# A change to a kernel

A Trainium2 kernel in raw Bass. Each change is traced through the code before it is run; then its result is given, and at the end why.

## The inputs

The reference program's inputs, by name, type and shape:

~~~text
x: float32 [32, 64, 1024]
itok_B_8_3872: int32 [32]
L0_cond_log_dt: float32 [64]
L0_cond_C: float32 [64, 64, 2]
L0_cond_log_A_real: float32 [64, 64]
L0_cond_A_imag: float32 [64, 64]
L0_cond_D: float32 [64]
L0_ffn_W: float32 [1024, 1024]
L0_ffn_b: float32 [1024]
L0_ffn_A: float32 [64, 1024]
L0_ffn_B: float32 [1024, 64]
L0_ffn_gate_w: float32 [4, 1024]
L0_ffn_gate_b: float32 [4]
~~~

## The kernel

This version passes the check below. Parts that the changes do not touch are left out, as marked.

~~~python
import math
from contextlib import ExitStack
import numpy as np
import concourse.bass as bass
from concourse import mybir
from concourse.alu_op_type import AluOpType as ALU
F32 = mybir.dt.float32
F32R = mybir.dt.float32r
F16 = mybir.dt.float16
BF16 = mybir.dt.bfloat16
I32 = mybir.dt.int32
ACT = mybir.ActivationFunctionType
AX = mybir.AxisListType
P = 128
BATCH, FEATURES, LENGTH = 32, 64, 1024
WAVES = 64
BLOCKS = LENGTH // P
HT = P // BATCH
TILES = FEATURES // HT
HG = 8
GROUPS = FEATURES // HG
QUADS = HG // HT
STEP = 32
RANKS = (8, 16, 32, 64)
RMAX = RANKS[-1]
COLS = LENGTH + RMAX + len(RANKS)
# ... lines 27 to 34 stand in the diff
LN2_LO = math.log(2.0) - LN2_HI
PI2_HI = 6.28125
PI2_MID = float(np.round((2 * math.pi - PI2_HI) * 2**20) / 2**20)
PI2_LO = 2 * math.pi - PI2_HI - PI2_MID
TURN = float(np.nextafter(np.float32(2 * math.pi), np.float32(0)))
EXPONENT_BITS = 0x7F800000
def later(t, n):
    return not isinstance(t, int) or t >= n
def known(n, below):
    return not isinstance(n, int) or 0 <= n < below
def uses(t, u):
    return (t - u) * 8 + 16
def build(nc, x_rows, x_cols, lengths, rates, coefs, skip, weights, bias, lora_b, gate_b, scratch, out):
    with ExitStack() as ctx:
        def sb(name, shape, dt=F32):
# ... lines 50 to 56 stand in the diff
        quarter = sb("quarter", [P, 1])
        quarter_rad = sb("quarter_rad", [P, 1])
        quarter_all = sb("quarter_all", [P, 1])
        twice_sign = sb("twice_sign", [P, 1])
        rate = sb("rate", [P, 4, FEATURES])
        coef = sb("coef", [P, 2, FEATURES])
        skip_q = sb("skip_q", [P, TILES])
# ... lines 64 to 66 left out
        pos_i = sb("pos_i", [P, BLOCKS], I32)
        pos_f = sb("pos_f", [P, BLOCKS])
        mask = sb("mask", [P, BLOCKS, BATCH])
        bias_all = sb("bias_all", [P, LENGTH])
        gate_bias = sb("gate_bias", [P, len(RANKS)])
        ex = {n: sb("ex_" + n, [P, 2, FEATURES]) for n in ("k", "r", "p", "e")}
        ex_bits = sb("ex_bits", [P, 2, FEATURES], I32)
        decay = sb("decay", [P, 2, FEATURES])
        theta = sb("theta", [P, 2, FEATURES])
# ... lines 76 to 85 stand in the diff
        kern = sb("kern", [P, QUADS, STEP])
        k_sizes = sb("k_sizes", [P, FEATURES], BF16)
        k_bound = sb("k_bound", [P, FEATURES])
        k_pow = sb("k_pow", [P, TILES])
# ... lines 90 to 96 stand in the diff
        b_lo = sb("b_lo", [P, LENGTH], F32R)
        xc = sb("xc", [P, 2, HT, BLOCKS, BATCH])
        x_hi = sb("x_hi", [P, 2, HT, BLOCKS * BATCH], F16)
        x_lo = sb("x_lo", [P, 2, HT, BLOCKS * BATCH], F16)
# ... lines 101 to 105 left out
        toep = sb("toep", [P, 2, 2, HT, LENGTH], F16)
        y = sb("y", [P, BLOCKS, HT, BATCH])
        y_hi = sb("y_hi", [P, 2, BLOCKS, P], F32R)
        y_lo = sb("y_lo", [P, 2, BLOCKS, P], F32R)
        res = sb("res", [P, 2, LENGTH])
        score = sb("score", [P, 4])
        best = sb("best", [P, 1])
        before = sb("before", [P, 8])
        open8 = sb("open8", [P, 8])
        z_open = sb("z_open", [P, 2, RMAX])
        z_parts = sb("z_parts", [P, P], F32R)
# ... lines 117 to 125 stand in the diff
        xr_in = [sem("xr_in0"), sem("xr_in1")]
# ... lines 127 to 133 stand in the diff
        pool_chain = sem("pool_chain")
        dve_chain = sem("dve_chain")
        rates_set = sem("rates_set")
# ... lines 137 to 139 left out
        phase_set = sem("phase_set")
        damp_set = sem("damp_set")
        whole_set = sem("whole_set")
# ... lines 143 to 156 stand in the diff
        y_set = sem("y_set")
        y_hi_set, y_lo_set = sem("y_hi_set"), sem("y_lo_set")
        lin_done = [sem(f"lin_done{c}") for c in range(3)]
# ... lines 160 to 164 left out
        res_set = sem("res_set")
        x_chain = sem("x_chain")
        unscale_set = sem("unscale_set")
        gate_chain = sem("gate_chain")
        block = ctx.enter_context(nc.Block())
        def bc(ap, axis, shape):
            return ap.unsqueeze(axis).broadcast_to(shape)
        def run_steps(eng, step):
            for t in range(2):
                step(t // 2, t, t % 2)
            with eng.Fori(1, TILES // 2 - 2) as i:
                for u in range(2):
                    step(i, i * 2 + u, u)
            for t in range(TILES - 4, TILES + 1):
                step(t // 2, t, t % 2)
        @block.sync
        def _(sp):
            def load_x(t, u):
                if later(t, 2):
                    sp.wait_ge(x_lo_set, t - 1)
# ... lines 185 to 197 stand in the diff
                sp.dma_start(toep[:, u].rearrange("p s h n -> p (s h) n"), src).then_inc(toep_in[u], 16)
            def store_kernels(g):
                at = [g * (QUADS * 2 * HT * KROW) + (j * KROW + P) for j in range(HT)]
                if not isinstance(g, int):
                    at = [sp.snap(a) for a in at]
                sp.wait_ge(k_split, g + 1)
# ... lines 204 to 279 stand in the diff
                if later(g, 1):
                    pool.wait_ge(k_summed, g)
                    pool.wait_ge(wave_set, g)
                for rates_of, table, done in ((decay, wave, damp_arg_set), (turns, phase, phase_set)):
                    if isinstance(g, int) and g == 0:
                        pool.wait_ge(rates_set if table is wave else turns_set, 1)
                    for s in range(2):
                        ins = pool.tensor_tensor(table[:, s], bc(rates_of[:, s, cols], 2, [P, HG, STEP]),
                                                 bc(ramp[:], 1, [P, HG, STEP]), ALU.mult)
                    ins.then_inc(done, 1)
            def split_y(t, u):
                pool.wait_ge(y_hi_set, t + 1)
                if later(t, 2):
                    pool.wait_ge(lin_done[1], t - 1)
                pool.tensor_tensor(y_lo[:, u], y[:].rearrange("p i h b -> p i (h b)"), y_hi[:, u].bitcast(F32),
                                   ALU.subtract).then_inc(y_lo_set, 1)
            def add_bias(t, u):
# ... lines 297 to 311 stand in the diff
                    multiply_ramp(i + 2)
                if known(t, TILES):
# ... lines 314 to 317 left out
        def _(act):
            def damp_waves(g):
                act.wait_ge(damp_arg_set, g + 1)
                act.activation(wave[:], wave[:], ACT.Exp).then_inc(damp_set, 1)
            def turn_waves(g):
                act.wait_ge(wrapped_set, g + 1)
                act.activation(phase[:], phase[:], ACT.Sin, bias=quarter_rad[:], scale=-TURN).then_inc(trig_set, 1)
            def split_x(t, u):
                act.wait_ge(x_scale_set, t + 1)
                if later(t, 2):
                    act.wait_ge(conv_done, 2 * t - 2)
                act.activation(x_hi[:, u], xc[:, u].rearrange("p h i b -> p h (i b)"), ACT.Copy,
# ... lines 330 to 337 stand in the diff
                    act.wait_ge(lin_done[1], t - 1)
                act.activation(y_hi[:, u], y[:].rearrange("p i h b -> p i (h b)"), ACT.Copy).then_inc(y_hi_set, 1)
            def split_z(t):
                act.wait_ge(z_turn_done, t + 1)
                if later(t, 1):
                    act.wait_ge(lin_done[1], t)
                act.activation(z_parts[:], z_turned[:, 0:P], ACT.Copy).then_inc(z_hi_set, 1)
            act.wait_ge(rates_set, 1)
            act.activation(sm["tanh"][:], decay[:, 0], ACT.Tanh, scale=0.5).then_inc(half_set, 1)
            damp_waves(0)
            act.wait_ge(turns_set, 1)
            act.activation(sm["sin"][:], turns[:, 0], ACT.Sin, scale=0.5 * TURN).then_inc(half_set, 1)
# ... lines 350 to 361 stand in the diff
                if known(t, TILES):
# ... lines 363 to 378 stand in the diff
                    pe.wait_ge(k_split, g)
                for q in range(QUADS):
                    mm = pe.matmul(k_sum[:, q], mode[:, HT * q:HT * q + HT], wave[:, 0, HT * q:HT * q + HT],
                                   start=True, stop=True)
                mm.then_inc(k_summed, 1)
            def sum_tops(t, u):
                pe.wait_ge(x_top_set, t + 1)
                pe.matmul(x_sum[:, u:u + 1], ones[:], x_top[:, u:u + 1], start=True, stop=True).then_inc(x_sum_done, 1)
            def convolve(t, u):
                if not isinstance(t, int) or t > 0:
# ... lines 389 to 395 stand in the diff
                        n = (BLOCKS - d) * BATCH
                        for part, x in ((0, x_hi), (0, x_lo), (1, x_hi)):
                            mm = pe.matmul(conv[h // 2][:, h % 2, d:BLOCKS], toep[:, u, part, h, d * P:(d + 1) * P],
                                           x[:, u, h, 0:n], start=(d == 0 and part == 0 and x is x_hi),
# ... lines 400 to 413 stand in the diff
                                           stop=(k == BLOCKS - 1 and first is y_lo))
# ... lines 415 to 426 stand in the diff
                    for rows, b in ((P, b_hi), (RMAX, b_lo)):
                        mm = pe.matmul(lin[c][:, 0:w], z_parts[0:rows], b[0:rows, c * CH:c * CH + w],
# ... lines 429 to 452 stand in the diff
            chained = [0]
# ... lines 454 to 503 stand in the diff
                dve.wait_ge(phase_set, g + 1)
                if later(g, 1):
                    dve.wait_ge(wrapped_set, g)
                dve.tensor_scalar(whole[:], phase[:], quarter[:], MAGIC, ALU.add, ALU.add).then_inc(whole_set, 1)
                dve.wait_ge(whole_set, g + 1)
                dve.scalar_tensor_tensor(out=phase[:], in0=whole[:], scalar=MAGIC, in1=phase[:],
                                         op0=ALU.subtract, op1=ALU.subtract).then_inc(wrapped_set, 1)
            def finish_waves(g):
                dve.wait_ge(damp_set, g + 1)
                dve.wait_ge(trig_set, g + 1)
                dve.tensor_tensor(wave[:], wave[:], phase[:], ALU.mult).then_inc(wave_set, 1)
            def weigh_waves(g):
                cols = slice(g * HG, g * HG + HG) if isinstance(g, int) else bass.ds(g * HG, HG)
                dve.wait_ge(wave_set, g + 1)
# ... lines 518 to 538 stand in the diff
                dve.wait_ge(kern_chain, 6 * g + 6)
                tt(k_parts[:, :, 1], kern[:], k_parts[:, :, 0], ALU.subtract).then_inc(k_split, 1)
            def top_x(t, u):
                dve.wait_ge(xc_in[u], uses(t, u))
                dve.tensor_reduce(x_top[:, u:u + 1], xc[:, u].rearrange("p h i b -> p (h i b)"), AX.X, ALU.max,
                                  apply_absolute_value=True).then_inc(x_top_set, 1)
            def scale_x(t, u):
                dve.wait_ge(x_sum_done, t + 1)
                dve.tensor_scalar(x_pow[:, u:u + 1], x_sum[:, u:u + 1], 2.0**-60, None, ALU.max).then_inc(x_chain, 1)
                dve.wait_ge(x_chain, 3 * t + 1)
                dve.tensor_scalar(x_pow[:, u:u + 1].bitcast(I32), x_pow[:, u:u + 1].bitcast(I32), EXPONENT_BITS, None,
                                  ALU.bitwise_and).then_inc(x_chain, 1)
                dve.wait_ge(x_chain, 3 * t + 2)
                dve.reciprocal(x_rec[:, u:u + 1], x_pow[:, u:u + 1]).then_inc(x_chain, 1)
                dve.wait_ge(x_chain, 3 * t + 3)
                dve.tensor_scalar(x_scale[:, u:u + 1], x_rec[:, u:u + 1], 2.0**14, None, ALU.mult)\
                    .then_inc(x_scale_set, 1)
            def split_x(t, u):
                dve.wait_ge(x_hi_set, t + 1)
                dve.scalar_tensor_tensor(
# ... lines 559 to 648 stand in the diff
                    stt(unscale[:, u:u + 1], x_pow[:, u:u + 1], 2.0**-28, k_pow[:, bass.ds(t, 1)], ALU.mult, ALU.mult)\
                        .then_inc(unscale_set, 1)
                    dve.wait_ge(unscale_set, t + 1)
                    if later(t, 1):
                        dve.wait_ge(y_lo_set, t)
                dve.wait_ge(conv_done, 2 * t + n + 1)
                for h in range(2):
                    ins = stt(y[:, :, 2 * n + h], conv[n][:, h], unscale[:, u:u + 1], mask[:], ALU.mult, ALU.mult)
                ins.then_inc(y_set, 1)
            def pick_rank(t):
                z = lin[2][:, Z0:Z0 + RMAX]
                dve.wait_ge(z_done, t + 1)
                tt(score[:], lin[2][:, Z0 + RMAX:Z0 + RMAX + 4], gate_bias[:], ALU.add).then_inc(gate_chain, 1)
# ... lines 662 to 664 left out
                tt(before[:, 2:4], score[:, 0:1].broadcast_to([P, 2]), score[:, 1:2].broadcast_to([P, 2]), ALU.max)\
                    .then_inc(gate_chain, 1)
                dve.wait_ge(gate_chain, 4 * t + 2)
                tt(before[:, 4:8], before[:, 2:3].broadcast_to([P, 4]), score[:, 2:3].broadcast_to([P, 4]), ALU.max)\
# ... lines 669 to 672 left out
                if later(t, 1):
                    dve.wait_ge(z_turn_done, t)
                for twice in range(2):
                    ins = tt(z_open[:, twice].rearrange("p (g c) -> p g c", g=8), z.rearrange("p (g c) -> p g c", g=8),
                             bc(open8[:], 2, [P, 8, 8]), ALU.mult)
                ins.then_inc(z_open_set, 1)
            def split_z(t):
                dve.wait_ge(z_hi_set, t + 1)
                tt(z_parts[RMAX:P], z_turned[RMAX:P, 0:P], z_parts[RMAX:P].bitcast(F32), ALU.subtract)\
                    .then_inc(z_lo_set, 1)
            def finish(t, u):
                dve.wait_ge(bias_set, t + 1)
                for c in (2, 0, 1):
                    w = Z0 if c == 2 else CH
                    dve.wait_ge(lin_done[c], t + 1)
# ... lines 688 to 695 stand in the diff
                    wrap_phases(i + 2)
# ... lines 697 to 710 stand in the diff
                    split_z(t - 1)
                    finish(t - 1, 1 - u)
            run_steps(dve, step)
def kernel(x, itok_B_8_3872, L0_cond_log_dt, L0_cond_C, L0_cond_log_A_real, L0_cond_A_imag, L0_cond_D,
# ... lines 715 to 720 left out
    x_rows = lay(x.transpose(1, 0, 2).reshape(TILES, P, LENGTH))
    x_cols = lay(x.reshape(BATCH, TILES, HT, BLOCKS, P)[..., ::-1].transpose(1, 4, 2, 3, 0))
    twice = lambda a: np.concatenate([a, a])
    log_dt = np.broadcast_to(np.asarray(L0_cond_log_dt), (WAVES, FEATURES))
    all_skip = np.broadcast_to(np.asarray(L0_cond_D), (WAVES, FEATURES))
    rates = lay(twice(np.stack([log_dt, np.asarray(L0_cond_log_A_real).T, np.asarray(L0_cond_A_imag).T, all_skip], 1)))
    coefs = lay(twice(np.asarray(L0_cond_C).transpose(1, 2, 0)))
    skip = lay(np.asarray(L0_cond_D).reshape(TILES, HT).T)
    weights = lay(np.concatenate([np.asarray(a) for a in (L0_ffn_W, L0_ffn_A, L0_ffn_gate_w)]).T
                  .reshape(BLOCKS, P, COLS))
    lora_b = lay(twice(np.asarray(L0_ffn_B).T))
    nc = bacc.Bacc("TRN2", target_bir_lowering=False, num_devices=1)
    arrays = {
        "x_rows": x_rows, "x_cols": x_cols, "lengths": lay(itok_B_8_3872), "rates": rates, "coefs": coefs,
        "skip": skip, "weights": weights, "bias": lay(L0_ffn_b), "lora_b": lora_b, "gate_b": lay(L0_ffn_gate_b),
# ... lines 736 to 742 left out
~~~

## The check

Each version is built for the chip and then run in the instruction-level simulator with its race detector on. The run must end, and the outputs must be finite and agree with the reference within bounds. A version can fail by a data race, a semaphore race, a deadlock, NaN or inf, wrong values, a read of memory that it has not written, or a refusal by the build. The simulator fills memory that was never written with NaN and refuses most reads of bytes that still belong to an earlier tile. The race detector takes semaphore waits and drains, with what follows from them, as order. Queue order serves between TensorE's matmuls and transposes, except in the row-tile case below; on another engine it does not order a compute instruction's write after an earlier compute instruction's read, whatever the distance. It also counts as data races, when nothing orders them, two engines on one PSUM bank and 32-partition quadrant, reads included; two matmuls from different row tiles of one tiling mode into one bank and quadrant; and two Pool instructions in which different Q7 cores both read or both write the same 16 partitions, the cores being counted from each operand's start partition. A wait on an engine's compute instruction covers its earlier compute instructions. Most reads of SBUF or PSUM bytes last written under another tensor's name are refused, padding included.

## Change 1, to the kernel above

~~~diff
--- before.py
+++ after.py
@@ -27,8 +27,8 @@
 CH = COLS // 3
 Z0 = LENGTH - 2 * CH
 KROW = P + LENGTH
-RAW = 4
-W_BEFORE_GROUP_1 = 6
+LENT = 4
+W_POOL = 6
 MAGIC = 12582912.0
 LOG2E = 1.0 / math.log(2.0)
 LN2_HI = 0.693359375
@@ -50,7 +50,6 @@
             return ctx.enter_context(nc.sbuf_tensor(name, shape, dt))
         def sem(name):
             return ctx.enter_context(nc.semaphore(name))
-        swap = sb("swap", [P, P])
         ident = sb("ident", [P, P])
         ramp_i = sb("ramp_i", [P, STEP], I32)
         ramp = sb("ramp", [P, STEP])
@@ -76,10 +75,12 @@
         turns = sb("turns", [P, 2, FEATURES])
         th_k = sb("th_k", [P, 2, FEATURES])
         sm = {n: sb("sm_" + n, [P, FEATURES]) for n in (
-            "tanh", "sin", "cos", "den", "em", "zre", "zim", "rabs2", "n1", "n2", "n3", "n4", "nre", "nim", "gre", "gim")}
+            "tanh", "sin", "cos", "den", "em", "zre", "zim", "ar2", "ai2", "rabs2", "cre_ar", "cre_ai", "cim_ar", "cim_ai",
+            "qre", "qim", "abs_skip", "n1", "n2", "n3", "n4", "gre", "gim")}
         phase = sb("phase", [P, 2, HG, STEP])
         whole = sb("whole", [P, 2, HG, STEP])
         wave = sb("wave", [P, 2, HG, STEP])
+        swapped = sb("swapped", [P, HG, STEP])
         mode_re = sb("mode_re", [P, HG, STEP])
         mode_im = sb("mode_im", [P, HG, STEP])
         mode = sb("mode", [P, HG, STEP])
@@ -90,7 +91,7 @@
         k_scale = sb("k_scale", [P, TILES])
         k_parts = sb("k_parts", [P, QUADS, 2, STEP], F16)
         zeros = sb("zeros", [P, P], F16)
-        w_raw = sb("w_raw", [P, RAW, COLS])
+        w_late = sb("w_late", [P, BLOCKS - LENT, COLS])
         w_hi = sb("w_hi", [P, BLOCKS, COLS], F32R)
         w_lo = sb("w_lo", [P, BLOCKS, COLS], F32R)
         b_hi = sb("b_hi", [P, LENGTH], F32R)
@@ -117,9 +118,11 @@
         conv = [ctx.enter_context(nc.psum_tensor(f"conv{n}", [P, 2, BLOCKS, BATCH], F32)) for n in range(2)]
         lin = [ctx.enter_context(nc.psum_tensor(f"lin{n}", [P, 512], F32)) for n in range(3)]
         z_turned = ctx.enter_context(nc.psum_tensor("z_turned", [P, 512], F32))
-        swapped = ctx.enter_context(nc.psum_tensor("swapped", [P, HG * STEP + 2], F32))
+        x_sum = ctx.enter_context(nc.psum_tensor("x_sum", [P, 2], F32))
         k_sum = ctx.enter_context(nc.psum_tensor("k_sum", [P, QUADS, HT, STEP], F32))
-        x_sum = swapped[:, HG * STEP:]
+        lent = toep[:].rearrange("p u s h n -> p u (s h n)").bitcast(F32)[:, :, 0:2 * COLS]\
+            .rearrange("p u (k c) -> p u k c", k=2)
+        w_raw = [lent[:, k // 2, k % 2] if k < LENT else w_late[:, k - LENT] for k in range(BLOCKS)] + [res[:, 1]]
         params_in, skip_in, len_in, bias_in = map(sem, ("params_in", "skip_in", "len_in", "bias_in"))
         w_in = [sem(f"w_in{k}") for k in range(0, BLOCKS + 1, 2)]
         xc_in = [sem("xc_in0"), sem("xc_in1")]
@@ -127,7 +130,7 @@
         toep_in = [sem("toep_in0"), sem("toep_in1")]
         stored = [sem("stored0"), sem("stored1")]
         pad_out = sem("pad_out")
-        toep_first = [sem(f"toep_first{h}") for h in range(HT)]
+        first = [sem(f"first{h}") for h in range(HT)]
         k_out = sem("k_out")
         consts_set = sem("consts_set")
         skip_zeroed = sem("skip_zeroed")
@@ -143,14 +146,16 @@
         wrapped_set = sem("wrapped_set")
         trig_set = sem("trig_set")
         wave_set = sem("wave_set")
-        swap_done = sem("swap_done")
+        swap_in = sem("swap_in")
         mode_chain = sem("mode_chain")
         mode_set = sem("mode_set")
         k_summed = sem("k_summed")
         kern_chain = sem("kern_chain")
         k_split = sem("k_split")
-        sizes_set, bound_done = sem("sizes_set"), sem("bound_done")
-        w_hi_set, w_lo_set = sem("w_hi_set"), sem("w_lo_set")
+        sizes_set, bound_done, bound_set = map(sem, ("sizes_set", "bound_done", "bound_set"))
+        w_hi_set = sem("w_hi_set")
+        w_lo_set = sem("w_lo_set")
+        w_lo_late_set = sem("w_lo_late_set")
         x_top_set, x_sum_done, x_scale_set, x_hi_set, x_lo_set = map(
             sem, ("x_top_set", "x_sum_done", "x_scale_set", "x_hi_set", "x_lo_set"))
         conv_done = sem("conv_done")
@@ -185,13 +190,15 @@
                 sp.dma_start(xc[:, u], x_cols[t]).then_inc(xc_in[u], 16)
             def load_res(t, u):
                 if isinstance(t, int) and t == 1:
-                    sp.wait_ge(w_lo_set, BLOCKS + 1)
+                    sp.wait_ge(w_lo_set, W_POOL + 1)
                 if later(t, 2):
                     sp.wait_ge(stored[u], uses(t - 2, u))
                 sp.dma_start(res[:, u], x_rows[t]).then_inc(xr_in[u], 16)
             def load_toep(t, u):
+                if isinstance(t, int) and t == 1:
+                    sp.wait_ge(w_lo_set, LENT)
                 if u == 0:
-                    sp.wait_ge(k_out, (t + 2) * (8 * HT))
+                    sp.wait_ge(k_out, t * (8 * HT))
                 if later(t, 2):
                     sp.wait_ge(conv_done, 2 * t - 2)
                 src = bass.AP(scratch.tensor, t * (HT * 2 * KROW) + 1, [[1, P], [KROW, 2 * HT], [1, LENGTH]])
@@ -204,76 +211,84 @@
                 for j in range(HT):
                     dst = bass.AP(scratch.tensor, at[j], [[STEP, STEP], [HT * KROW, 2 * QUADS], [1, STEP]])
                     src = k_parts[STEP * j:STEP * (j + 1)].rearrange("p q s c -> p (q s) c")
-                    sp.dma_start(dst, src).then_inc(k_out, 16)
+                    sp.dma_start(dst, src).then_inc(first[j] if isinstance(g, int) and g == 0 else k_out, 16)
+            def swap_waves(g):
+                sp.wait_ge(wave_set, g + 1)
+                sp.dma_start(swapped[0:WAVES], wave[WAVES:P, 1]).then_inc(swap_in, 16)
+                sp.dma_start(swapped[WAVES:P], wave[0:WAVES, 1]).then_inc(swap_in, 16)
             def store(t, u):
-                sp.wait_ge(res_set, 3 * t + 3)
-                sp.dma_start(out[t], res[:, u]).then_inc(stored[u], 16)
+                if isinstance(t, int) and t == TILES - 1:
+                    for n, c in enumerate((2, 0, 1)):
+                        w = Z0 if c == 2 else CH
+                        sp.wait_ge(res_set, 3 * t + 1 + n)
+                        sp.dma_start(out[t, :, c * CH:c * CH + w], res[:, u, c * CH:c * CH + w]).then_inc(stored[u], 16)
+                else:
+                    sp.wait_ge(res_set, 3 * t + 3)
+                    sp.dma_start(out[t], res[:, u]).then_inc(stored[u], 16)
             def load_w(k):
                 if k >= BLOCKS:
-                    sp.dma_start(res[:, 1], lora_b).then_inc(w_in[k // 2], 16)
+                    sp.dma_start(w_raw[k], lora_b).then_inc(w_in[k // 2], 16)
                 else:
-                    if k >= RAW:
-                        sp.wait_ge(w_lo_set, k + 2 - RAW)
-                    sp.dma_start(w_raw[:, k % RAW:k % RAW + 2], weights[k:k + 2].rearrange("k p c -> p k c"))\
-                        .then_inc(w_in[k // 2], 16)
+                    dst = lent[:, k // 2] if k < LENT else w_late[:, k - LENT:k - LENT + 2]
+                    sp.dma_start(dst, weights[k:k + 2].rearrange("k p c -> p k c")).then_inc(w_in[k // 2], 16)
             sp.dma_start(rate[:], rates).then_inc(params_in, 16)
             sp.dma_start(coef[:], coefs).then_inc(params_in, 16)
-            load_x(0, 0)
             load_w(0)
+            load_w(2)
             sp.wait_ge(skip_zeroed, 1)
             for j in range(HT):
                 sp.dma_start(skip_q[STEP * j:STEP * j + 1, :], skip[j:j + 1, :]).then_inc(skip_in, 16)
             sp.wait_ge(consts_set, 1)
             sp.dma_start(bass.AP(scratch.tensor, 0, [[KROW, 2 * FEATURES], [1, P]]), zeros[:]).then_inc(pad_out, 16)
-            load_w(2)
+            load_x(0, 0)
             load_w(4)
             load_x(1, 1)
             load_w(6)
+            load_w(BLOCKS)
             sp.dma_start(len_i[:], lengths.partition_broadcast(P)).then_inc(len_in, 16)
-            load_w(BLOCKS)
             sp.dma_start(bias_all[:], bias.partition_broadcast(P)).then_inc(bias_in, 16)
             sp.dma_start(gate_bias[:], gate_b.partition_broadcast(P)).then_inc(bias_in, 16)
+            swap_waves(0)
             store_kernels(0)
-            sp.wait_ge(k_out, 16 * HT)
+            sp.wait_ge(w_lo_set, 2)
             sp.wait_ge(pad_out, 16)
             for h in range(HT):
+                sp.wait_ge(first[h], 16)
                 src = bass.AP(scratch.tensor, h * KROW + 1, [[1, P], [HT * KROW, 2], [1, LENGTH]])
-                sp.dma_start(toep[:, 0, :, h], src).then_inc(toep_first[h], 16)
+                sp.dma_start(toep[:, 0, :, h], src).then_inc(first[h], 16)
+            load_toep(1, 1)
+            swap_waves(1)
             def step(i, t, u):
                 if known(t + 2, TILES):
                     load_x(t + 2, u)
-                if known(t + 1, TILES):
+                if known(t + 1, TILES) and later(t, 1):
                     load_toep(t + 1, 1 - u)
                 if known(t, TILES):
                     load_res(t, u)
                 if u == 0 and known(i + 1, GROUPS):
                     store_kernels(i + 1)
+                if u == 1 and known(i + 2, GROUPS):
+                    swap_waves(i + 2)
                 if later(t, 1):
                     store(t - 1, 1 - u)
             run_steps(sp, step)
             for u in range(2):
-                sp.wait_ge(stored[u], uses(TILES - 2 + u, u))
+                sp.wait_ge(stored[u], uses(TILES - 2 + u, u) + 32 * u)
         @block.gpsimd
         def _(pool):
             pool.memset(skip_q[:], 0.0).then_inc(skip_zeroed, 1)
             pool.iota(ramp_i[:], [[1, STEP]], base=0, channel_multiplier=0).then_inc(pool_chain, 1)
             pool.iota(pos_i[:], [[P, BLOCKS]], base=0, channel_multiplier=1).then_inc(pool_chain, 1)
-            pool.memset(swap[:], 0.0).then_inc(pool_chain, 1)
             pool.memset(ident[:], 0.0).then_inc(pool_chain, 1)
-            pool.wait_ge(pool_chain, 4)
+            pool.wait_ge(pool_chain, 3)
             pool.tensor_copy(ramp[:], ramp_i[:]).then_inc(pool_chain, 1)
             pool.tensor_copy(pos_f[:], pos_i[:]).then_inc(pool_chain, 1)
-            pool.affine_select(out=swap[:], in_=swap[:], compare_op=ALU.not_equal, fill=1.0, base=WAVES,
-                               pattern=[[-1, P]], channel_multiplier=1).then_inc(pool_chain, 1)
             pool.affine_select(out=ident[:], in_=ident[:], compare_op=ALU.not_equal, fill=1.0, base=0,
-                               pattern=[[-1, P]], channel_multiplier=1).then_inc(pool_chain, 1)
-            pool.wait_ge(pool_chain, 8)
-            pool.affine_select(out=swap[:], in_=swap[:], compare_op=ALU.not_equal, fill=-1.0, base=-WAVES,
                                pattern=[[-1, P]], channel_multiplier=1).then_inc(pool_chain, 1)
             pool.memset(zeros[:], 0.0).then_inc(pool_chain, 1)
             pool.memset(ones[:], 1.0).then_inc(pool_chain, 1)
             pool.memset(before[:, 0:1], -3.0e38).then_inc(pool_chain, 1)
-            pool.wait_ge(pool_chain, 12)
+            pool.wait_ge(pool_chain, 9)
             pool.engine_nop().then_inc(consts_set, 1)
             def multiply_ramp(g):
                 cols = slice(g * HG, g * HG + HG) if isinstance(g, int) else bass.ds(g * HG, HG)
@@ -297,15 +312,12 @@
                 pool.wait_ge(xr_in[u], uses(t, u))
                 pool.tensor_tensor(res[:, u], res[:, u], bias_all[:], ALU.add).then_inc(bias_set, 1)
             multiply_ramp(0)
-            for k in range(BLOCKS + 1):
-                if k == W_BEFORE_GROUP_1:
+            for n, k in enumerate((*range(W_POOL), BLOCKS)):
+                if k == 2:
                     multiply_ramp(1)
                 pool.wait_ge(w_hi_set, k + 1)
-                if k < BLOCKS:
-                    lo, raw, hi = w_lo[:, k], w_raw[:, k % RAW], w_hi[:, k]
-                else:
-                    lo, raw, hi = b_lo[:], res[:, 1], b_hi[:]
-                pool.tensor_tensor(lo, raw, hi.bitcast(F32), ALU.subtract).then_inc(w_lo_set, 1)
+                lo, hi = (w_lo[:, k], w_hi[:, k]) if k < BLOCKS else (b_lo[:], b_hi[:])
+                pool.tensor_tensor(lo, w_raw[k], hi.bitcast(F32), ALU.subtract).then_inc(w_lo_set, 1)
             pool.wait_ge(bias_in, 32)
             def step(i, t, u):
                 if u == 1 and known(i + 2, GROUPS):
@@ -330,8 +342,7 @@
                                scale=x_scale[:, u:u + 1]).then_inc(x_hi_set, 1)
             def split_w(k):
                 act.wait_ge(w_in[k // 2], 16)
-                hi, raw = (w_hi[:, k], w_raw[:, k % RAW]) if k < BLOCKS else (b_hi[:], res[:, 1])
-                act.activation(hi, raw, ACT.Copy).then_inc(w_hi_set, 1)
+                act.activation(w_hi[:, k] if k < BLOCKS else b_hi[:], w_raw[k], ACT.Copy).then_inc(w_hi_set, 1)
             def split_y(t, u):
                 act.wait_ge(y_set, 2 * t + 2)
                 if later(t, 2):
@@ -350,12 +361,15 @@
             act.activation(sm["cos"][:], turns[:, 0], ACT.Sin, bias=quarter_all[:], scale=0.5 * TURN)\
                 .then_inc(half_set, 1)
             turn_waves(0)
-            for k in range(BLOCKS + 1):
-                if k == W_BEFORE_GROUP_1:
-                    split_x(0, 0)
-                    damp_waves(1)
-                    turn_waves(1)
+            for k in range(6):
                 split_w(k)
+            split_x(0, 0)
+            damp_waves(1)
+            turn_waves(1)
+            split_w(6)
+            split_w(7)
+            split_x(1, 1)
+            split_w(BLOCKS)
             def step(i, t, u):
                 if u == 1 and known(i + 2, GROUPS):
                     damp_waves(i + 2)
@@ -363,16 +377,13 @@
                     split_y(t, u)
                 if u == 1 and known(i + 2, GROUPS):
                     turn_waves(i + 2)
-                if known(t + 1, TILES):
+                if known(t + 1, TILES) and later(t, 1):
                     split_x(t + 1, 1 - u)
                 if later(t, 1):
                     split_z(t - 1)
             run_steps(act, step)
         @block.tensor
         def _(pe):
-            def swap_waves(g):
-                pe.wait_ge(wave_set, g + 1)
-                pe.matmul(swapped[:, 0:HG * STEP], swap[:], wave[:, 1], start=True, stop=True).then_inc(swap_done, 1)
             def sum_waves(g):
                 pe.wait_ge(mode_set, g + 1)
                 if later(g, 1):
@@ -389,7 +400,7 @@
                     pe.wait_ge(toep_in[u], uses(t, u) - 16 * (1 - u))
                 for h in range(HT):
                     if isinstance(t, int) and t == 0:
-                        pe.wait_ge(toep_first[h], 16)
+                        pe.wait_ge(first[h], 32)
                     if h % 2 == 0 and later(t, 1):
                         pe.wait_ge(y_set, 2 * t - 1 + h // 2)
                     for d in range(BLOCKS):
@@ -400,14 +411,17 @@
                                            stop=(d == BLOCKS - 1 and part == 1))
                     if h % 2 == 1:
                         mm.then_inc(conv_done, 1)
-            def linear(t, u):
+            def linear(t, u, g=None):
                 pe.wait_ge(y_lo_set, t + 1)
                 for n, c in enumerate((2, 0, 1)):
                     if later(t, 1):
                         pe.wait_ge(res_set, 3 * t - 2 + n)
                     for k in range(BLOCKS):
                         if isinstance(t, int) and t == 0 and c == 2:
-                            pe.wait_ge(w_lo_set, k + 1)
+                            if k < W_POOL:
+                                pe.wait_ge(w_lo_set, k + 1)
+                            else:
+                                pe.wait_ge(w_lo_late_set, k - W_POOL + 1)
                         for first, second in ((y_hi, w_hi), (y_hi, w_lo), (y_lo, w_hi)):
                             mm = pe.matmul(lin[c][:, 0:CH], first[:, u, k], second[:, k, c * CH:(c + 1) * CH],
                                            start=(k == 0 and first is y_hi and second is w_hi),
@@ -415,12 +429,14 @@
                     if c == 2:
                         mm.then_inc(z_done, 1)
                     if c == 0:
+                        if g is not None:
+                            sum_waves(g)
                         pe.wait_ge(z_open_set, t + 1)
                         if later(t, 1):
                             pe.wait_ge(z_lo_set, t)
                         pe.transpose(z_turned[:, 0:P], z_open[:], ident[:]).then_inc(z_turn_done, 1)
                 if isinstance(t, int) and t == 0:
-                    pe.wait_ge(w_lo_set, BLOCKS + 1)
+                    pe.wait_ge(w_lo_set, W_POOL + 1)
                 pe.wait_ge(z_lo_set, t + 1)
                 for c in (2, 0, 1):
                     w = Z0 if c == 2 else CH
@@ -429,24 +445,23 @@
                                        start=False, stop=True, skip_group_check=True)
                     mm.then_inc(lin_done[c], 1)
             pe.wait_ge(consts_set, 1)
-            sum_tops(0, 0)
-            swap_waves(0)
             pe.wait_ge(sizes_set, 1)
             pe.matmul(k_sum[:].rearrange("p q h c -> p (q h c)")[:, 0:FEATURES], ones[:], k_sizes[:],
                       start=True, stop=True).then_inc(bound_done, 1)
+            pe.wait_ge(bound_set, 1)
             sum_waves(0)
+            sum_tops(0, 0)
+            sum_tops(1, 1)
             def step(i, t, u):
                 if known(t, TILES):
                     pe.wait_ge(x_lo_set, t + 1)
-                    if u == 0 and known(i + 1, GROUPS):
-                        swap_waves(i + 1)
                     convolve(t, u)
-                if u == 0 and known(i + 1, GROUPS):
-                    sum_waves(i + 1)
-                if known(t + 1, TILES):
+                if isinstance(t, int) and t == 0:
+                    sum_waves(1)
+                if known(t + 1, TILES) and later(t, 1):
                     sum_tops(t + 1, 1 - u)
                 if later(t, 1):
-                    linear(t - 1, 1 - u)
+                    linear(t - 1, 1 - u, i + 1 if u == 0 and known(i + 1, GROUPS) else None)
             run_steps(pe, step)
         @block.vector
         def _(dve):
@@ -454,50 +469,67 @@
             def link(ins):
                 ins.then_inc(dve_chain, 1)
                 chained[0] += 1
-            def settle():
-                dve.wait_ge(dve_chain, chained[0])
+                return chained[0]
+            def settle(upto=None):
+                dve.wait_ge(dve_chain, upto or chained[0])
+            s = {n: v[:] for n, v in sm.items()}
+            tt = dve.tensor_tensor
+            def stt(o, a, scalar, b, op0, op1):
+                return dve.scalar_tensor_tensor(out=o, in0=a, scalar=scalar, in1=b, op0=op0, op1=op1)
             for tile, upper, lower in ((quarter, 0.25, 0.0), (quarter_rad, 0.25 * TURN, 0.0), (twice_sign, 2.0, -2.0)):
                 link(dve.memset(tile[0:WAVES], upper))
                 link(dve.memset(tile[WAVES:P], lower))
             link(dve.memset(quarter_all[:], 0.25 * TURN))
             dve.wait_ge(params_in, 32)
-            arg = rate[:, 0:2]
-            link(dve.tensor_scalar(ex["k"][:], arg, LOG2E, MAGIC, ALU.mult, ALU.add))
-            settle()
-            link(dve.tensor_scalar(ex["k"][:], ex["k"][:], MAGIC, None, ALU.subtract))
-            settle()
-            link(dve.scalar_tensor_tensor(out=ex["r"][:], in0=ex["k"][:], scalar=-LN2_HI, in1=arg, op0=ALU.mult, op1=ALU.add))
-            settle()
-            link(dve.scalar_tensor_tensor(out=ex["r"][:], in0=ex["k"][:], scalar=-LN2_LO, in1=ex["r"][:],
-                                          op0=ALU.mult, op1=ALU.add))
-            link(dve.tensor_scalar(ex["k"][:], ex["k"][:], 126.0, -126.0, ALU.min, ALU.max))
-            settle()
+            arg, ai, cre, cim = rate[:, 0:2], rate[:, 2], coef[:, 0], coef[:, 1]
+            n = link(dve.tensor_scalar(ex["k"][:], arg, LOG2E, MAGIC, ALU.mult, ALU.add))
+            link(tt(s["ai2"], ai, ai, ALU.mult))
+            settle(n)
+            n = link(dve.tensor_scalar(ex["k"][:], ex["k"][:], MAGIC, None, ALU.subtract))
+            link(tt(s["cim_ai"], cim, ai, ALU.mult))
+            settle(n)
+            n = link(stt(ex["r"][:], ex["k"][:], -LN2_HI, arg, ALU.mult, ALU.add))
+            link(tt(s["cre_ai"], cre, ai, ALU.mult))
+            settle(n)
+            link(stt(ex["r"][:], ex["k"][:], -LN2_LO, ex["r"][:], ALU.mult, ALU.add))
+            n = link(dve.tensor_scalar(ex["k"][:], ex["k"][:], 126.0, -126.0, ALU.min, ALU.max))
+            link(stt(s["abs_skip"], rate[:, 3], -1.0, rate[:, 3], ALU.mult, ALU.max))
+            settle(n)
+            n = link(dve.tensor_scalar(ex["p"][:], ex["r"][:], 1.0 / math.factorial(7), None, ALU.mult))
             link(dve.tensor_scalar(ex_bits[:], ex["k"][:], 127.0, float(1 << 23), ALU.add, ALU.mult))
-            link(dve.tensor_scalar(ex["p"][:], ex["r"][:], 1.0 / math.factorial(7), None, ALU.mult))
-            for n in range(6, 0, -1):
-                settle()
-                link(dve.scalar_tensor_tensor(out=ex["p"][:], in0=ex["p"][:], scalar=1.0 / math.factorial(n),
-                                              in1=ex["r"][:], op0=ALU.add, op1=ALU.mult))
-            settle()
-            link(dve.scalar_tensor_tensor(out=ex["e"][:], in0=ex["p"][:], scalar=1.0, in1=ex_bits[:].bitcast(F32),
-                                          op0=ALU.add, op1=ALU.mult))
-            settle()
-            dt, ar, ai = ex["e"][:, 0], ex["e"][:, 1], rate[:, 2]
-            link(dve.scalar_tensor_tensor(out=decay[:, 0], in0=ar, scalar=-1.0, in1=dt, op0=ALU.mult, op1=ALU.mult))
-            link(dve.tensor_tensor(theta[:, 0], ai, dt, ALU.mult))
-            settle()
-            link(dve.tensor_scalar(theta[:, 1], theta[:, 0], float(STEP), None, ALU.mult))
+            for f in range(6, 0, -1):
+                settle(n)
+                n = link(stt(ex["p"][:], ex["p"][:], 1.0 / math.factorial(f), ex["r"][:], ALU.add, ALU.mult))
+            settle()
+            link(stt(ex["e"][:], ex["p"][:], 1.0, ex_bits[:].bitcast(F32), ALU.add, ALU.mult))
+            settle()
+            dt, ar = ex["e"][:, 0], ex["e"][:, 1]
+            n = link(stt(decay[:, 0], ar, -1.0, dt, ALU.mult, ALU.mult))
+            m = link(tt(theta[:, 0], ai, dt, ALU.mult))
+            settle(n)
             dve.tensor_scalar(decay[:, 1], decay[:, 0], float(STEP), None, ALU.mult).then_inc(rates_set, 1)
-            settle()
-            link(dve.tensor_scalar(th_k[:], theta[:], 1.0 / (2 * math.pi), MAGIC, ALU.mult, ALU.add))
-            settle()
-            link(dve.tensor_scalar(th_k[:], th_k[:], MAGIC, None, ALU.subtract))
-            for part in (PI2_HI, PI2_MID, PI2_LO):
-                settle()
-                link(dve.scalar_tensor_tensor(out=theta[:], in0=th_k[:], scalar=-part, in1=theta[:],
-                                              op0=ALU.mult, op1=ALU.add))
+            settle(m)
+            n = link(dve.tensor_scalar(theta[:, 1], theta[:, 0], float(STEP), None, ALU.mult))
+            link(tt(s["ar2"], ar, ar, ALU.mult))
+            settle(n)
+            n = link(dve.tensor_scalar(th_k[:], theta[:], 1.0 / (2 * math.pi), MAGIC, ALU.mult, ALU.add))
+            link(tt(s["cre_ar"], cre, ar, ALU.mult))
+            settle(n)
+            n = link(dve.tensor_scalar(th_k[:], th_k[:], MAGIC, None, ALU.subtract))
+            link(tt(s["cim_ar"], cim, ar, ALU.mult))
+            for part, between in (
+                    (PI2_HI, (s["rabs2"], s["ar2"], s["ai2"], ALU.add)),
+                    (PI2_MID, (s["qre"], s["cim_ai"], s["cre_ar"], ALU.subtract)),
+                    (PI2_LO, (s["qim"], s["cre_ai"], s["cim_ar"], ALU.add))):
+                settle(n)
+                n = link(stt(theta[:], th_k[:], -part, theta[:], ALU.mult, ALU.add))
+                link(tt(*between))
             settle()
             dve.tensor_scalar(turns[:], theta[:], 1.0 / (2 * math.pi), None, ALU.mult).then_inc(turns_set, 1)
+            link(dve.reciprocal(s["rabs2"], s["rabs2"]))
+            settle()
+            link(tt(s["qre"], s["qre"], s["rabs2"], ALU.mult))
+            link(tt(s["qim"], s["qim"], s["rabs2"], ALU.mult))
             dve.wait_ge(turns_set, 1)
             dve.wait_ge(consts_set, 1)
             def wrap_phases(g):
@@ -518,21 +550,22 @@
                 if later(g, 1):
                     dve.wait_ge(k_summed, g)
                 tt(mode_re[:], wave[:, 1], bc(sm["gre"][:, cols], 2, [P, HG, STEP]), ALU.mult).then_inc(mode_chain, 1)
-                dve.wait_ge(swap_done, g + 1)
-                tt(mode_im[:], swapped[:, 0:HG * STEP].rearrange("p (h a) -> p h a", h=HG),
-                   bc(sm["gim"][:, cols], 2, [P, HG, STEP]), ALU.mult).then_inc(mode_chain, 1)
+                dve.wait_ge(swap_in, 32 * g + 32)
+                tt(mode_im[:], swapped[:], bc(sm["gim"][:, cols], 2, [P, HG, STEP]), ALU.mult).then_inc(mode_chain, 1)
                 dve.wait_ge(mode_chain, 2 * g + 2)
                 tt(mode[:], mode_re[:], mode_im[:], ALU.add).then_inc(mode_set, 1)
             def take_kernels(g):
                 dve.wait_ge(k_summed, g + 1)
                 if later(g, 1):
                     dve.wait_ge(k_split, g)
-                    dve.wait_ge(k_out, g * (16 * HT))
+                if later(g, 2):
+                    dve.wait_ge(k_out, (g - 1) * (16 * HT))
+                quads = slice(g * QUADS, g * QUADS + QUADS) if isinstance(g, int) else bass.ds(g * QUADS, QUADS)
                 for j in range(HT):
-                    dve.tensor_copy(kern[STEP * j:STEP * (j + 1)], k_sum[STEP * j:STEP * (j + 1), :, j])\
+                    rows = slice(STEP * j, STEP * (j + 1))
+                    tt(kern[rows], k_sum[rows, :, j], bc(k_scale[rows, quads], 2, [STEP, QUADS, STEP]), ALU.mult)\
                         .then_inc(kern_chain, 1)
                 dve.wait_ge(kern_chain, 6 * g + 4)
-                quads = slice(g * QUADS, g * QUADS + QUADS) if isinstance(g, int) else bass.ds(g * QUADS, QUADS)
                 tt(kern[:, :, 0], kern[:, :, 0], skip_q[:, quads], ALU.add).then_inc(kern_chain, 1)
                 dve.wait_ge(kern_chain, 6 * g + 5)
                 dve.tensor_copy(k_parts[:, :, 0], kern[:]).then_inc(kern_chain, 1)
@@ -559,90 +592,74 @@
                     out=x_lo[:, u].rearrange("p h n -> p (h n)"), in0=xc[:, u].rearrange("p h i b -> p (h i b)"),
                     scalar=x_scale[:, u:u + 1], in1=x_hi[:, u].rearrange("p h n -> p (h n)"), op0=ALU.mult,
                     op1=ALU.subtract).then_inc(x_lo_set, 1)
-            s = {n: v[:] for n, v in sm.items()}
-            tt = dve.tensor_tensor
-            def stt(o, a, scalar, b, op0, op1):
-                return dve.scalar_tensor_tensor(out=o, in0=a, scalar=scalar, in1=b, op0=op0, op1=op1)
+            def split_w(k):
+                dve.wait_ge(w_hi_set, k + 1)
+                tt(w_lo[:, k], w_raw[k], w_hi[:, k].bitcast(F32), ALU.subtract).then_inc(w_lo_late_set, 1)
             wrap_phases(0)
-            top_x(0, 0)
             dve.wait_ge(half_set, 3)
-            link(dve.tensor_scalar(s["den"], s["tanh"], -1.0, 1.0, ALU.mult, ALU.add))
+            n = link(dve.tensor_scalar(s["den"], s["tanh"], -1.0, 1.0, ALU.mult, ALU.add))
             link(tt(s["n1"], s["sin"], s["sin"], ALU.mult))
             link(tt(s["n2"], s["sin"], s["cos"], ALU.mult))
-            link(tt(s["n3"], ar, ar, ALU.mult))
-            link(tt(s["n4"], ai, ai, ALU.mult))
-            settle()
+            settle(n)
             link(dve.reciprocal(s["den"], s["den"]))
-            link(tt(s["rabs2"], s["n3"], s["n4"], ALU.add))
             settle()
             link(stt(s["em"], s["tanh"], 2.0, s["den"], ALU.mult, ALU.mult))
-            link(dve.reciprocal(s["rabs2"], s["rabs2"]))
-            settle()
-            link(stt(s["n3"], s["em"], 1.0, s["n1"], ALU.add, ALU.mult))
-            link(stt(s["n4"], s["em"], 1.0, s["n2"], ALU.add, ALU.mult))
-            settle()
+            settle()
+            n = link(stt(s["n3"], s["em"], 1.0, s["n1"], ALU.add, ALU.mult))
+            m = link(stt(s["n4"], s["em"], 1.0, s["n2"], ALU.add, ALU.mult))
+            settle(n)
             link(stt(s["zre"], s["n3"], -2.0, s["em"], ALU.mult, ALU.add))
+            settle(m)
             link(dve.tensor_scalar(s["zim"], s["n4"], 2.0, None, ALU.mult))
             settle()
-            link(tt(s["n1"], ar, s["zre"], ALU.mult))
-            link(tt(s["n2"], ai, s["zim"], ALU.mult))
-            link(stt(s["n3"], s["zim"], -1.0, ar, ALU.mult, ALU.mult))
-            link(tt(s["n4"], ai, s["zre"], ALU.mult))
-            settle()
-            link(tt(s["nre"], s["n2"], s["n1"], ALU.subtract))
-            link(tt(s["nim"], s["n3"], s["n4"], ALU.subtract))
-            settle()
-            cre, cim = coef[:, 0], coef[:, 1]
-            link(tt(s["n1"], cre, s["nre"], ALU.mult))
-            link(tt(s["n2"], cim, s["nim"], ALU.mult))
-            link(tt(s["n3"], cre, s["nim"], ALU.mult))
-            link(tt(s["n4"], cim, s["nre"], ALU.mult))
-            settle()
-            link(tt(s["zre"], s["n1"], s["n2"], ALU.subtract))
-            link(tt(s["zim"], s["n3"], s["n4"], ALU.add))
-            settle()
-            link(stt(s["gre"], s["zre"], twice_sign[:], s["rabs2"], ALU.mult, ALU.mult))
-            link(stt(s["gim"], s["zim"], twice_sign[:], s["rabs2"], ALU.mult, ALU.mult))
+            link(stt(s["n1"], s["qre"], twice_sign[:], s["zre"], ALU.mult, ALU.mult))
+            n = link(stt(s["n2"], s["qim"], twice_sign[:], s["zim"], ALU.mult, ALU.mult))
+            link(stt(s["n3"], s["qim"], 2.0, s["zre"], ALU.mult, ALU.mult))
+            m = link(stt(s["n4"], s["qre"], 2.0, s["zim"], ALU.mult, ALU.mult))
+            settle(n)
+            link(tt(s["gre"], s["n1"], s["n2"], ALU.add))
+            settle(m)
+            link(tt(s["gim"], s["n3"], s["n4"], ALU.subtract))
+            finish_waves(0)
             settle()
             link(stt(s["n1"], s["gre"], -1.0, s["gre"], ALU.mult, ALU.max))
             link(stt(s["n2"], s["gim"], -1.0, s["gim"], ALU.mult, ALU.max))
             settle()
             tt(k_sizes[:], s["n1"], s["n2"], ALU.add).then_inc(sizes_set, 1)
-            link(stt(s["n3"], rate[:, 3], -1.0, rate[:, 3], ALU.mult, ALU.max))
-            finish_waves(0)
-            settle()
             dve.wait_ge(bound_done, 1)
-            link(tt(k_bound[:], k_sum[:].rearrange("p q h c -> p (q h c)")[:, 0:FEATURES], s["n3"], ALU.add))
-            settle()
+            stt(k_bound[:], k_sum[:].rearrange("p q h c -> p (q h c)")[:, 0:FEATURES], 2.0**-60, s["abs_skip"],
+                ALU.max, ALU.add).then_inc(bound_set, 1)
+            weigh_waves(0)
+            dve.wait_ge(bound_set, 1)
             link(dve.tensor_reduce(k_pow[:], k_bound[:].rearrange("p (t h) -> p t h", h=HT), AX.X, ALU.max))
             settle()
-            link(dve.tensor_scalar(k_pow[:], k_pow[:], 2.0**-60, None, ALU.max))
-            settle()
             link(dve.tensor_scalar(k_pow[:].bitcast(I32), k_pow[:].bitcast(I32), EXPONENT_BITS, None, ALU.bitwise_and))
             settle()
             link(dve.reciprocal(k_scale[:], k_pow[:]))
             settle()
             link(dve.tensor_scalar(k_scale[:], k_scale[:], 2.0**14, None, ALU.mult))
             settle()
-            by_tile = bc(k_scale[:], 2, [P, TILES, HT])
-            for g_part in (s["gre"], s["gim"]):
-                view = g_part.rearrange("p (t h) -> p t h", h=HT)
-                link(tt(view, view, by_tile, ALU.mult))
             dve.wait_ge(skip_in, 16 * HT)
             link(tt(skip_q[:], skip_q[:], k_scale[:], ALU.mult))
             settle()
-            weigh_waves(0)
+            take_kernels(0)
+            top_x(0, 0)
+            top_x(1, 1)
+            dve.wait_ge(x_sum_done, 2)
             scale_x(0, 0)
-            take_kernels(0)
+            wrap_phases(1)
             split_x(0, 0)
-            top_x(1, 1)
+            scale_x(1, 1)
+            finish_waves(1)
             dve.wait_ge(len_in, 16)
             link(dve.tensor_copy(len_f[:], len_i[:]))
             settle()
             link(tt(mask[:], bc(pos_f[:], 2, [P, BLOCKS, BATCH]), bc(len_f[:], 1, [P, BLOCKS, BATCH]), ALU.is_lt))
             settle()
-            wrap_phases(1)
-            finish_waves(1)
+            split_w(6)
+            weigh_waves(1)
+            split_x(1, 1)
+            split_w(7)
             dve.wait_ge(bias_in, 32)
             def take_y(t, u, n):
                 if n == 0:
@@ -688,8 +705,6 @@
                     tt(res[:, u, c * CH:c * CH + w], res[:, u, c * CH:c * CH + w], lin[c][:, 0:w], ALU.add)\
                         .then_inc(res_set, 1)
             def step(i, t, u):
-                if u == 0 and known(i + 1, GROUPS):
-                    weigh_waves(i + 1)
                 if known(t + 1, TILES) and later(t, 1):
                     top_x(t + 1, 1 - u)
                 if u == 1 and known(i + 2, GROUPS):
@@ -697,14 +712,18 @@
                 if known(t, TILES):
                     take_y(t, u, 0)
                     take_y(t, u, 1)
-                if u == 0 and known(i + 1, GROUPS):
-                    take_kernels(i + 1)
-                if known(t + 1, TILES):
+                if isinstance(t, int) and t == 0:
+                    take_kernels(1)
+                if known(t + 1, TILES) and later(t, 1):
                     scale_x(t + 1, 1 - u)
+                if u == 0 and known(i + 1, GROUPS) and later(t, 1):
+                    weigh_waves(i + 1)
                 if later(t, 1):
                     pick_rank(t - 1)
-                if known(t + 1, TILES):
+                if known(t + 1, TILES) and later(t, 1):
                     split_x(t + 1, 1 - u)
+                if u == 0 and known(i + 1, GROUPS) and later(t, 1):
+                    take_kernels(i + 1)
                 if u == 1 and known(i + 2, GROUPS):
                     finish_waves(i + 2)
                 if later(t, 1):
~~~

### Trace

1. Inventory, in diff order.
- Constants: `RAW` becomes `LENT = 4`, and `W_POOL = 6` appears.
- SBUF: `swap` goes, `swapped` moves from PSUM to SBUF, `sm` grows from 16 to 23 names, and `w_raw` becomes views of `toep`, `w_late` and `res[:, 1]`.
- PSUM: `x_sum` is its own tensor.
- Semaphores: `toep_first` becomes `first`; `swap_in`, `bound_set` and `w_lo_late_set` are new; `swap_done` goes.
- SP: new prologue order, `swap_waves` by DMA, group 0 counted on `first`, last store in three parts.
- Pool: fewer constants; weights 0..5 and b only.
- ACT: `split_x(1, 1)` in the prologue.
- PE: `sum_waves` inside `linear`.
- DVE: new algebra, partial `settle(n)`, `k_scale` applied in `take_kernels`, weights 6 and 7 split there.

2. Views. One `u` of `toep` is 2*4*1024 F16 = 4096 F32, and `2*COLS` = 2184 fits. k=0,1 lie in u=0, k=2,3 in u=1, k=4..7 in `w_late[:, 0..3]`. The list has nine entries, so `w_raw[8]` is `res[:, 1]`. The bytes are written by `load_w` before `w_in[k // 2]` reaches 16.

3. Can the first toep DMAs overwrite weights still being read? SP waits `w_lo_set` 2 before u=0 and 4 before `load_toep(1, 1)`. Pool's subtraction waits `w_hi_set` k+1, so ACT's read is covered too. DVE reads only `w_late`. `load_res(1, 1)` waits `w_lo_set` 7, which is the b entry after six weights. The later toep writes cover every F16 element that PE reads.

4. `first` and `k_out`. Store j writes scratch rows of head j only; SP waits `first[h]` 16, then issues the toep DMA that brings it to 32, and PE waits 32. `load_toep(1, 1)` has no `k_out` wait, but it follows all four waits, and group 0 holds tiles 0 and 1; `pad_out` is waited too. For t=2 the wait is 2*32 = 64, all of group 1; for t=14 it is 448, groups 1..7. Each total is exactly what has been issued, so no partial count can meet it.

5. `take_kernels(1)` has lost its `k_out` wait. Can it overwrite `k_parts` while group 0 is being stored? It follows `take_y(0, 0, 1)`, which waits `conv_done` 2. Those matmuls waited `first[0..3]` >= 32, which implies all four stores landed. For g=2 the wait is 64, for g=7 it is 384. No overlap remains.

6. Swap by DMA. Both copies wait `wave_set` g+1, and DVE waits `swap_in` 32g+32. Pool's `multiply_ramp(g+1)` rewrites `wave` after `k_summed` g+1, which follows `mode_set`, which follows the `swap_in` wait. The next swap needs `wave_set` g+2 from a DVE instruction after `mode_im(g)`, so `swapped` is free and the semaphore had reached its full earlier total.

7. Sign of the swap. The old matrix gave -wave[m+64] in the upper half and +wave[m-64] below, times ±2G: both -2G times the other half, G = qre*zim - qim*zre. Now `gim` = n3 - n4 = 2(qim*zre - qre*zim) = -2G. Expanding the old products with qre = cim*ai - cre*ar and qim = cre*ai + cim*ar gives the real part qre*zre + qim*zim, as n1 + n2 does. Values agree.

8. Partial settles. `cim_ar` is issued after the second `th_k`; its use comes in the third loop trip, and trip 2's settle on trip 1's theta covers it. `rabs2` and `qre` inputs are older still. `n1`/`n2` are covered by the full settle after `den`, n3 and n4 by `settle(n)` and `settle(m)`. Overwrites of n1..n4 come after full settles. DVE is strict FIFO according to the Trainium skill's queue description, and this chain is incremented only by DVE. One write-after-read stands out: `ex["k"]` is clamped right after the `ex["r"]` step reads it, with no wait. Those two instructions are adjacent without a wait in the checked version as well, on the same bytes, so that run already exercised exactly this pair; the diff adds no instance.

9. Scale. `k_sum[rows, :, j]` is [32, 2, 32]; `k_scale[rows, quads]` broadcasts to the same, tile 2g+q. Only one operand is in PSUM, and the starts agree by quadrant. `skip_q` is scaled and settled first. The `k_bound` read is closed against `sum_waves(0)` by `bound_set`.

10. PSUM banks. Would `x_sum` sharing a bank with `k_sum` matter? `sum_tops(0, 0)` waits `x_top_set`, issued after `take_kernels(0)`; DVE waits `x_sum_done` 2 before reading `x_sum`; `sum_waves(1)` waits `mode_set` 2, after both scale reads. In a middle trip, `sum_waves(i+1)` waits a mode built after `scale_x`, and the next `sum_tops` waits a `top_x` after `take_kernels`. Safe under either placement.

11. Deadlock, prologue. Pool's `multiply_ramp(1)` needs `k_summed` 1, from `weigh_waves(0)`, which needs only `swap_waves(0)`. ACT then does weights 2..5 (only `w_in`), `split_x(0, 0)`, and group 1's waves; DVE has done `scale_x(0, 0)` and `wrap_phases(1)`. `scale_x(1, 1)` precedes DVE's first wait on weight 6, so ACT's `split_x(1, 1)` can run. `swap_waves(1)` sits behind `w_lo_set` 4, reachable once the ramp is done.

12. Deadlock, loop. At t=2: DVE runs take_y, scale, `weigh_waves(2)`, `pick_rank(1)`, split_x, `take_kernels(2)`. PE runs convolve, tops, c=2 (z_done), c=0, `sum_waves(2)` (mode ready), then `z_open_set`. Neither waits backwards. t=12 uses g=7; t=14 passes None. At t=1 SP reaches `load_res(1, 1)` before the `wave_set` 3 wait.

13. Final stores: 7*16 + 48 = 160 = 128 + 32 on `stored[1]`, and 128 on `stored[0]`. The res_set waits are 46, 47, 48 for column blocks 2, 0, 1, as `finish` writes them. Pool constants: three, then six more, nine.

14. Space. Net growth is 1792 + 1024 - 512 = 2304 B per partition. The printed large tensors sum to about 204,000 B, below 208 KiB; the omitted lines hold small ones as far as names tell.

15. Weighing: no fault was found. The riskiest accesses are the toep DMAs over lent weight bytes, closed by `sp.wait_ge(w_lo_set, 2)` and `sp.wait_ge(w_lo_set, LENT)`, and the `k_parts` overwrite in step 5, closed by `first[h]` >= 32 through `conv_done`. The forecast is a pass.

Verdict before the run: it passes the check (chance of passing: 85 in 100).

### Result

The version passed the check.

## Why change 1 passed

A near version failed with a data race:

~~~text
PsumBankConflict: PSUM bank conflict (core 0): PE WRITE(x_sum) and the earlier DVE READ(x_sum) both use PSUM bank 6, partitions 0-31, and nothing orders them: the earlier instruction is DVE instruction #84 and engine PE is only synchronized with DVE instructions through #83.
Prior Instruction I-2266 : DVE TensorScalarPtr wait:S[x_sum_done]>=1 out=[dt.float32@x_pow_set:[[2, 128], [1, 1]]] in=[dt.float32@x_sum_set:[[2, 128], [1, 1]], 0.0000000000000000008673617379884035] op0=AluOpType.max reverse0=False op1=AluOpType.bypass reverse1=False apply_transpose=False is_tensor_scalar_addr=False is_scalar_tensor_tensor=False is_tensor_tensor_scan=False negate_second_output=False  update:S[x_chain]++1
[cut]
~~~

From that version to this one:

~~~diff
--- before.py
+++ after.py
@@ -554,5 +554,5 @@
                 tt(mode_im[:], swapped[:], bc(sm["gim"][:, cols], 2, [P, HG, STEP]), ALU.mult).then_inc(mode_chain, 1)
                 dve.wait_ge(mode_chain, 2 * g + 2)
-                tt(mode[:], mode_re[:], mode_im[:], ALU.subtract).then_inc(mode_set, 1)
+                tt(mode[:], mode_re[:], mode_im[:], ALU.add).then_inc(mode_set, 1)
             def take_kernels(g):
                 dve.wait_ge(k_summed, g + 1)
@@ -646,4 +646,5 @@
             top_x(0, 0)
             top_x(1, 1)
+            dve.wait_ge(x_sum_done, 2)
             scale_x(0, 0)
             wrap_phases(1)
~~~

The easiest place to break was the pair of top sums in the new prologue. PE issues `sum_tops(0, 0)` and `sum_tops(1, 1)` back to back. The second waits only for `x_top_set` 2, which DVE raises in `top_x(1, 1)`, before any scaling. `scale_x(0, 0)` itself waits for `x_sum_done` 1, which the first sum already meets. Its read of `x_sum` could therefore meet the second sum's write in the same bank.

The added `dve.wait_ge(x_sum_done, 2)` holds DVE until both writes are complete. Later trips need no such line: `sum_tops(t+1)` waits for `top_x(t+1)`, which DVE issues after `scale_x(t)`.

The near version lacks that wait. Its message names a PE write of `x_sum`, the DVE read with `wait:S[x_sum_done]>=1`, and bank 6. It says PE is synchronized with DVE only through #83, while the read is #84. That #83 is `top_x(1, 1)` is likely, since it directly precedes the read.

The two tiles use different columns, which does not help. The check counts two engines on one bank and quadrant as a race. The Trainium skill's PSUM page reports collision errors on trn2 for such pairs, even at disjoint columns. The near version was not run on a chip.

The trace in hindsight. Step 10 decided it: "DVE waits x_sum_done 2 before reading x_sum" is the order whose removal gave the race. It weighed `x_sum` sharing a bank with `k_sum`, but did not say that the two sums' own columns share one bank. Step 15 then named the toep DMAs and `k_parts` as riskiest instead.

Step 11 is false in "which needs only `swap_waves(0)`": `weigh_waves(0)` also waits for `wave_set` 1 and stands behind `bound_done` 1, and `sum_waves(0)` needs `bound_set` 1 as well. No cycle follows.

Step 14 leaned partly on left-out declarations; the build's acceptance settles the space question. Step 8 closed the `ex["k"]` clamp on the earlier version's pass; the result settles it for the checker only.

To carry over. When a prologue issues two TensorE writes into one PSUM bank and quadrant and another engine reads the first result, check that the reader waits for the last write or that the later write waits for the read, even if the columns differ.
